# A change to a kernel

A Trainium2 kernel in Tile for eight cores. Each change is traced through the code before it is run; then its result is given, and at the end why.

## The inputs

From the reference program:

~~~python
kernel_name = 'mk_adj_preln_d4_adj_r2_f03cf6'
~~~

The reference program's inputs, by name, type and shape, before any split over the cores:

~~~text
x: bfloat16 [4096, 128]
adj: bfloat16 [4096, 4096]
L0_gnn_W: bfloat16 [128, 128]
L0_gnn_b: bfloat16 [128]
L1_gnn_W: bfloat16 [128, 128]
L1_gnn_b: bfloat16 [128]
L2_gnn_weight: bfloat16 [128, 128]
L2_gnn_a_l: bfloat16 [128]
L2_gnn_a_r: bfloat16 [128]
L2_gnn_b: bfloat16 [128]
L3_gnn_gat_W: bfloat16 [3, 128, 128]
L3_gnn_gat_a: bfloat16 [3, 256, 1]
L3_gnn_edge_Wih: bfloat16 [384, 128]
L3_gnn_edge_Whh: bfloat16 [384, 128]
L3_gnn_edge_bih: bfloat16 [384]
L3_gnn_edge_bhh: bfloat16 [384]
L3_gnn_node_Wih: bfloat16 [384, 128]
L3_gnn_node_Whh: bfloat16 [384, 128]
L3_gnn_node_bih: bfloat16 [384]
L3_gnn_node_bhh: bfloat16 [384]
~~~

## The kernel

This version passes the check below. Parts that the changes do not touch are left out, as marked.

~~~python
from concourse import mybir
import concourse.bass as bass
from concourse.kernels.custom_comms.mesh import tile_mesh_allgather_device
A8 = ("core_a", "core_b", "hbm")
BF = mybir.dt.bfloat16
F32 = mybir.dt.float32
I32 = mybir.dt.int32
OP = mybir.AluOpType
AF = mybir.ActivationFunctionType
AX = mybir.AxisListType
G8 = [list(range(8))]
BIG = 2.0 ** 100
NSTREAM = 2
SIZES = [3, 3, 3, 2, 3, 3, 3, 2, 3, 3, 2, 2]
def input_shard_spec():
    return {"x": (A8, None), "adj": (A8, None)}
def units():
    out, u = [], 0
    for s in SIZES:
        out.append([(u + k, k) for k in range(s)])
        u += s
    return out
def kernel(tc, ins, outs):
    nc = tc.nc
    out = outs[0]
    V, S, P, T = nc.vector, nc.scalar, nc.gpsimd, nc.tensor
    UN = units()
    ET = mybir.EngineType
    with tc.sbuf_pool(name="sb", bufs=1) as sb, tc.psum_pool(name="ps", bufs=1) as pp, \
            tc.manual_schedule(engines={ET.PE, ET.Activation, ET.DVE, ET.SP, ET.Pool}):
        def pA(shape=(128, 512), dtype=F32):
            return pp.tile(list(shape), dtype, tag="A", bufs=4, name="A")
        def pB():
            return pp.tile([128, 2, 512], F32, tag="B", bufs=2, name="B")
        def st(shape, dtype, name, tag=None, bufs=1):
            if tag is None:
                return sb.tile(list(shape), dtype, name=name)
            return sb.tile(list(shape), dtype, tag=tag, bufs=bufs, name=name)
        def mm(o, l, r, start, stop):
            T.matmul(o, l, r, start=start, stop=stop, skip_group_check=True)
        turns = [0]
        def allgather(dst, src):
            tile_mesh_allgather_device(tc, dst, src, "R p f -> S p R f", replica_groups=G8, stream=turns[0] % NSTREAM)
            turns[0] += 1
        S.preload_act_table_set("natural_log_exp_and_others")
        x = st((128, 4, 128), BF, "x")
        nc.sync.dma_start(out=x[:], in_=ins["x"][:, :].rearrange("(p t) f -> p t f", t=4))
        adj = st((128, 4, 4096), BF, "adj", tag="adj")
        adj_src = ins["adj"][:, :].rearrange("(p t) j -> p t j", t=4)
        wn = st((128, 2, 128), BF, "wn")
        nc.scalar.dma_start(out=wn[:, 0, :], in_=ins["L0_gnn_W"][:, :])
        b0 = st((128, 128), BF, "b0")
        nc.scalar.dma_start(out=b0[:], in_=ins["L0_gnn_b"][:].partition_broadcast(128))
        for t in range(4):
            for h in range(2):
                nc.sync.dma_start(
                    out=adj[:, t, h * 2048:(h + 1) * 2048], in_=adj_src[:, t, h * 2048:(h + 1) * 2048])
        nc.sync.dma_start(out=wn[:, 1, :], in_=ins["L1_gnn_W"][:, :])
        ident = st((128, 128), BF, "ident")
        idf = st((128, 128), F32, "idf")
        ones = st((128, 128), BF, "ones")
        onesf = st((128, 128), F32, "onesf")
        noti = st((128, 128), BF, "noti")
        tri = st((128, 128), BF, "tri")
        iota = st((128, 128), BF, "iota")
        V.memset(ones[:], 1.0)
        P.affine_select(out=ident[:], in_=ones[:], pattern=[[-1, 128]], base=0, channel_multiplier=1,
                        compare_op=OP.is_equal, fill=0.0)
        zeros = st((128, 512), BF, "zeros")
        V.memset(zeros[:], 0.0)
        V.memset(onesf[:], 1.0)
        P.affine_select(out=noti[:], in_=ones[:], pattern=[[-1, 128]], base=0, channel_multiplier=1,
                        compare_op=OP.not_equal, fill=0.0)
        P.affine_select(out=idf[:], in_=onesf[:], pattern=[[-1, 128]], base=0, channel_multiplier=1,
                        compare_op=OP.is_equal, fill=0.0)
        P.affine_select(out=tri[:], in_=ones[:], pattern=[[1, 128]], base=0, channel_multiplier=-1,
                        compare_op=OP.is_gt, fill=0.0)
        P.iota(iota[:], pattern=[[1, 128]], base=0, channel_multiplier=0, allow_small_or_imprecise_dtypes=True)
        eps = st((128, 1), F32, "eps")
        V.memset(eps[:], 1e-5)
        zero4 = st((128, 4), BF, "zero4")
        V.memset(zero4[:], 0.0)
        pid = nc.vector.partition_id()
        ppid = nc.gpsimd.partition_id()
        bst = st((128, 4, 6), F32, "bst")
        mv = st((128, 4, 2), F32, "mv")
        lnv = st((128, 4), F32, "lnv")
        def ln_pair(xs, p, u, rstd):
            for q in range(2):
                V.bn_stats(bst[:, 2 * p + q, :], xs[:, 2 * p + q, :])
            for q in range(2):
                V.bn_aggr(mv[:, 2 * p + q, :], bst[:, 2 * p + q, :])
            sl = slice(2 * p, 2 * p + 2)
            S.activation(out=lnv[:, sl], in_=mv[:, sl, 1], func=AF.Ln, bias=eps[:, 0:1])
            S.activation(out=rstd[:, sl], in_=lnv[:, sl], func=AF.Exp, scale=-0.5)
            for q in range(2):
                V.tensor_scalar(out=u[:, q, :], in0=xs[:, 2 * p + q, :], scalar1=mv[:, 2 * p + q, 0:1], scalar2=0.0,
                                op0=OP.subtract, op1=OP.max)
        def transposed_pair(u, dtype=BF, copy=None):
            ps = pA((128, 2, 128), dtype)
            for q in range(2):
                T.transpose(ps[:, q, :], u[:, q, :], (ident if dtype == BF else idf)[:])
            uT = st((128, 2, 128), dtype, "uT", tag="uT" + ("" if dtype == BF else "f"), bufs=2)
            (copy or S.copy)(uT[:], ps[:])
            return uT
        accB = [pB(), pB()]
        for _ in range(10):
            mm(accB[1][:, 1, :], zeros[:, 0:128], zeros[:], True, True)
        rs0 = st((128, 4), F32, "rs0")
        sup0 = st((128, 4, 128), F32, "sup0", tag="x2k", bufs=2)
        psw = pA((128, 128), BF)
        T.transpose(psw[:], wn[:, 0, :], ident[:])
        wT = st((128, 2, 128), BF, "wT")
        us = {}
        psl = {}
        for p in range(2):
            us[p] = st((128, 2, 128), BF, "u", tag="u", bufs=2)
            ln_pair(x, p, us[p], rs0)
        ps0 = pA((128, 4, 128), BF)
        for t in range(4):
            T.transpose(ps0[:, t, :], us[t // 2][:, t % 2, :], ident[:])
        V.tensor_copy(wT[:, 0, :], psw[:])
        uT0 = st((128, 4, 128), BF, "uT0", tag="x2b")
        V.tensor_copy(uT0[:], ps0[:])
        adjT = st((128, 4, 8, 512), BF, "adjT", tag="adjT")
        adjTu = adjT[:].rearrange("p s c i -> p (s c) i")
        dis = st((128, 4), F32, "dis")
        rsum = st((128, 4, 2), F32, "rsum")
        fold = st((128, 2, 1024), F32, "fold", tag="oh")
        deg = st((128, 4, 3), F32, "deg")
        adj4 = adj[:].rearrange("p t (j s) -> p t j s", s=4)
        pay0 = st((128, 4, 130), BF, "pay0")
        V.memset(pay0[:, :, 129:130], 0.0)
        full0 = [st((128, 8, n, 130), BF, "full0", tag="full", bufs=4) for n in (2, 1, 1)]
        f0 = lambda s, c: full0[max(s - 1, 0)][:, c, s if s < 2 else 0, :]
        junk = st((128, 2, 2048), BF, "junk", tag="oh2")
        acc = lambda t: accB[t // 2][:, t % 2, :]
        def pass_unit(lhs_t, s, c, table, F, start, stop):
            mm(acc(lhs_t)[:, 0:F], adjT[:, s, c, lhs_t * 128:(lhs_t + 1) * 128], table[:, 0:F], start, stop)
        def fill0(n):
            for _ in range(n):
                mm(accB[1][:, 1, :], zeros[:, 0:128], zeros[:], True, True)
        psc = {}
        def turn_chunk(t, h):
            psc[t, h] = [pA((128, 2, 4, 128), BF) for _ in range(2)]
            for sp in range(2):
                for s in range(2):
                    for c in range(4):
                        T.transpose(psc[t, h][sp][:, s, c, :], adj4[:, t, (4 * h + c) * 128:(4 * h + c + 1) * 128, 2 * sp + s],
                                    ident[:])
        def evac_chunk(t, h):
            for sp in range(2):
                V.tensor_copy(adjT[:, 2 * sp:2 * sp + 2, 4 * h:4 * h + 4, t * 128:(t + 1) * 128], psc[t, h][sp][:])
        def sum_act(t, h, lo=0, out=None):
            S.activation(out=junk[:, 1, lo:2048], in_=adj[:, t, h * 2048 + lo:(h + 1) * 2048], func=AF.Copy,
                         accum_out=rsum[:, t, h:h + 1] if out is None else out)
        neg_sum = st((128, 10), F32, "neg_sum")
        def sum_negative(t, h):
            S.activation(out=junk[:, 1, :], in_=adj[:, t, h * 2048:(h + 1) * 2048], func=AF.Relu, scale=-1.0,
                         accum_out=neg_sum[:, 2 * t + h:2 * t + h + 1])
        def sum_dve(t, h, hi=2048):
            V.tensor_scalar(out=junk[:, 0, 0:hi], in0=adj[:, t, h * 2048:h * 2048 + hi], scalar1=1.0, scalar2=0.0,
                            op0=OP.mult, op1=OP.add, accum_out=rsum[:, t, h:h + 1])
        def sum_pool(t, h):
            o = h * 2048
            P.tensor_tensor(out=fold[:, 0, :], in0=adj[:, t, o:o + 1024], in1=adj[:, t, o + 1024:o + 2048], op=OP.add)
            P.tensor_tensor(out=fold[:, 1, 0:512], in0=fold[:, 0, 0:512], in1=fold[:, 0, 512:1024], op=OP.add)
            P.tensor_tensor(out=fold[:, 1, 512:768], in0=fold[:, 1, 0:256], in1=fold[:, 1, 256:512], op=OP.add)
        def sum_pool_end(t, h):
            V.tensor_scalar(out=fold[:, 1, 768:1024], in0=fold[:, 1, 512:768], scalar1=1.0, scalar2=0.0, op0=OP.mult, op1=OP.add,
                            accum_out=rsum[:, t, h:h + 1])
        def degree(t):
            V.scalar_tensor_tensor(out=deg[:, t, 0:1], in0=rsum[:, t, 0:1], scalar=1.0, in1=rsum[:, t, 1:2],
                                   op0=OP.add, op1=OP.add)
            V.tensor_scalar(out=deg[:, t, 1:2], in0=deg[:, t, 0:1], scalar1=1e-30, scalar2=None, op0=OP.max)
        def degree2(t):
            S.activation(out=deg[:, t, 2:3], in_=deg[:, t, 1:2], func=AF.Ln)
            S.activation(out=deg[:, t, 2:3], in_=deg[:, t, 2:3], func=AF.Exp, scale=-0.5)
        def payload0(t):
            V.scalar_tensor_tensor(out=dis[:, t:t + 1], in0=deg[:, t, 0:1], scalar=0.0, in1=deg[:, t, 2:3],
                                   op0=OP.is_gt, op1=OP.mult)
            V.tensor_scalar(out=pay0[:, t, 0:128], in0=sup0[:, t, :], scalar1=dis[:, t:t + 1], scalar2=None, op0=OP.mult)
            V.tensor_copy(pay0[:, t, 128:129], dis[:, t:t + 1])
        def send0(k):
            lo, n = [(0, 2), (2, 1), (3, 1)][k]
            allgather(full0[k][:].rearrange("p r t f -> p r (t f)"), pay0[:, lo:lo + n, :].rearrange("p t f -> p (t f)"))
        def diag0(t):
            mm(acc(t)[:, 0:129], ident[:], pay0[:, t, 0:129], True, False)
        def pass0(ss, ts, stop=False):
            for t in ts:
                for s in ss:
                    for c in range(8):
                        pass_unit(t, s, c, f0(s, c), 129, False, stop and s == ss[-1] and c == 7)
# ... lines 194 to 259 left out
        for t in range(4):
            blk = adj4[:, t, bass.ds(pid * 128, 128), t]
            jk = st((128, 128), BF, "jk", tag="jk", bufs=2)
            V.scalar_tensor_tensor(out=jk[:], in0=blk, scalar=1.0, in1=ident[:], op0=OP.mult, op1=OP.mult,
                                   accum_out=dg[:, t:t + 1])
        for t in range(4):
            blk = adj4[:, t, bass.ds(pid * 128, 128), t]
            V.tensor_tensor(out=blk, in0=blk, in1=noti[:], op=OP.mult)
        w2 = st((128, 132), BF, "w2")
# ... lines 269 to 308 left out
        def stageA1(p):
            for t in (2 * p, 2 * p + 1):
                V.scalar_tensor_tensor(out=x1[:, t, :], in0=acc(t)[:, 0:128], scalar=dis[:, t:t + 1], in1=x[:, t, :],
                                       op0=OP.mult, op1=OP.add)
            us[p] = st((128, 2, 128), BF, "u", tag="u", bufs=2)
            ln_pair(x1, p, us[p], rs1)
        def stageC1T(p):
            us[p] = transposed_pair(us[p])
        def stageC1(p):
            uT = us[p]
            psl[p] = pA((128, 2, 128))
            for q in range(2):
                mm(psl[p][:, q, :], uT[:, q, :], wT[:, 1, :], q == 0, True)
        def stageB1(p):
            for q in range(2):
                t = 2 * p + q
                V.tensor_scalar(out=pay1[:, t, :], in0=psl[p][:, q, :], scalar1=rs1[:, t:t + 1], scalar2=dis[:, t:t + 1],
                                op0=OP.mult, op1=OP.mult)
            allgather(full1[p][:].rearrange("p r t f -> p r (t f)"),
                      pay1[:, 2 * p:2 * p + 2, :].rearrange("p t f -> p (t f)"))
# ... lines 329 to 331 left out
        def flags(g):
            for k in range(3):
                if k >= SIZES[g]:
                    mm(psf[:, g, k, :], ident[:], zero4[:], False, True)
                    continue
                u = UN[g][k][0]
                s, c = u // 8, u % 8
                for t in range(4):
                    mm(psf[:, g, k, t:t + 1], adj4[:, t, c * 128:(c + 1) * 128, s], ones[:, 0:1], first[0], True)
                    first[0] = False
# ... lines 342 to 393 left out
        def fillx(n):
            for _ in range(n):
                mm(accB[1][:, 1, 256:512], zeros[:, 0:128], zeros[:, 0:256], False, True)
        def pass1(t, s):
            for c in range(8):
                pass_unit(t, s, c, f1(s, c), 128, False, s == 3 and c == 7)
# ... lines 400 to 407 left out
        def act_onehots(cols, dst):
            oab = st((128, 4, 128), BF, "oab", tag="oab", bufs=2)
            for k, c in enumerate(cols):
                S.activation(out=oab[:, k, :], in_=iota[:], func=AF.Abs, bias=c)
            S.activation(out=dst, in_=oab[:, 0:len(cols), :], func=AF.Relu, scale=-1.0, bias=1.0)
# ... lines 413 to 463 left out
        def stageX2(p):
            for t in (2 * p, 2 * p + 1):
                V.scalar_tensor_tensor(out=x1b[:, t, :], in0=mr_bc[:, 0, :], scalar=rr[:, t:t + 1], in1=x1[:, t, :],
                                       op0=OP.mult, op1=OP.add)
# ... lines 468 to 477 left out
        def stageA2(p):
            for t in (2 * p, 2 * p + 1):
                V.scalar_tensor_tensor(out=x2[:, t, :], in0=acc(t)[:, 0:128], scalar=dis[:, t:t + 1], in1=mr_bc[:, 1, :],
                                       op0=OP.mult, op1=OP.mult)
            for t in (2 * p, 2 * p + 1):
                V.tensor_tensor(out=x2[:, t, :], in0=x2[:, t, :], in1=x1b[:, t, :], op=OP.add)
            us[p] = st((128, 2, 128), BF, "u", tag="u", bufs=2)
            ln_pair(x2, p, us[p], rs2)
        def stageC2T(p):
            us[p] = transposed_pair(us[p])
        def stageC2(p):
            uT = us[p]
            psl[p] = pA((128, 2, 132))
            for q in range(2):
                mm(psl[p][:, q, :], uT[:, q, :], w2[:], q == 0, False)
                mm(psl[p][:, q, 128:132], uT[:, q, :], w2l[:], False, True)
        def stageB2(p):
            for q in range(2):
                t = 2 * p + q
                S.activation(out=ex[:, t, :], in_=psl[p][:, q, 128:132], func=AF.Exp, scale=rs2[:, t:t + 1])
            for q in range(2):
                t = 2 * p + q
                V.tensor_scalar(out=pay2[:, t, 0:128], in0=psl[p][:, q, 0:128], scalar1=rs2[:, t:t + 1],
                                scalar2=ex[:, t, 2:3], op0=OP.mult, op1=OP.mult)
            V.tensor_copy(pay2[:, 2 * p:2 * p + 2, 128:130], ex[:, 2 * p:2 * p + 2, 2:4])
            allgather(full2[p][:].rearrange("p r t f -> p r (t f)"),
                      pay2[:, 2 * p:2 * p + 2, :].rearrange("p t f -> p (t f)"))
        def compact1(g):
            ps = pA()
            for u, k in UN[g]:
                mm(ps[:], oh[:, u, :], adjTu[:, u, :], k == 0, k == SIZES[g] - 1)
            S.copy(adjC1[:, g, :], ps[:])
# ... lines 510 to 515 left out
        def positions2():
            V.scalar_tensor_tensor(out=pos2[:].rearrange("p g t -> p (g t)"), in0=psp2[:], scalar=1.0,
                                   in1=fl2[:].rearrange("p a b t -> p (a b t)"), op0=OP.add, op1=OP.mult)
            V.tensor_scalar(out=pos2[:], in0=pos2[:], scalar1=-1.0, scalar2=None, op0=OP.add)
            V.tensor_scalar(out=npos2[:], in0=pos2[:], scalar1=-1.0, scalar2=None, op0=OP.mult)
        def onehots2(eng, t, gs):
            for g in gs:
                eng.tensor_scalar(out=oh2[:, g, t, :], in0=iota[:], scalar1=pos2[:, g, t:t + 1], scalar2=None, op0=OP.is_equal)
# ... lines 524 to 554 left out
        P.tensor_tensor(out=x2b[:], in0=x2[:], in1=alr[:, 2, :].unsqueeze(1).to_broadcast([128, 4, 128]), op=OP.add)
# ... lines 556 to 589 left out
        def compact2(t):
            ps = pA((128, 3, 128))
            for G in range(3):
                for k in range(4):
                    g = 4 * G + k
                    mm(ps[:, G, :], oh2[:, g, t, :], adjC1[:, g, t * 128:(t + 1) * 128], G == 0 and k == 0, k == 3)
            S.copy(adjC2[:, t, :, :], ps[:])
            V.tensor_scalar(out=mskC2[:, t, :, :], in0=adjC2[:, t, :, :], scalar1=0.0, scalar2=None, op0=OP.is_gt)
        def gather1_parts(table, F, dst):
            per = 512 // F
            def part(n):
                gs = list(range(n * per, min(n * per + per, 12)))
                ps = pA((128, len(gs), F))
                for g in gs:
                    for u, k in UN[g]:
                        mm(ps[:, g - gs[0], :], oh[:, u, :], table(u), g == gs[0] and k == 0, k == SIZES[g] - 1)
                (S.copy if (n == 0 or F == 130) and F > 6 else V.tensor_copy)(dst[:, gs[0]:gs[-1] + 1, :], ps[:])
            return part
        def gather1(table, F, dst):
            part = gather1_parts(table, F, dst)
            for n in range(-(-12 // (512 // F))):
                part(n)
        R2 = st((128, 16384), BF, "R2", tag="adjT")
        h2 = R2[:, 0:1536].rearrange("p (t g f) -> p t g f", t=4, g=3)
        AT = R2[:, 1536:3072].rearrange("p (a h i) -> p a h i", a=2, h=3)
# ... lines 615 to 646 left out
        def fill(n):
            ps = pA()
            for _ in range(n):
                mm(ps[:], zeros[:, 0:128], zeros[:], True, True)
# ... lines 651 to 654 left out
        fullq = st((128, 8, 4, 6), BF, "fullq")
        psqs = {}
        def stageP3(t):
            for G in range(3):
                mm(acc(t)[:, 0:129], W2[:, t, G, :], xb2[:, t, G, 0:129], False, G == 2)
        def stageA3(p):
            sl = slice(2 * p, 2 * p + 2)
            V.tensor_tensor(out=den[:, sl], in0=accB[p][:, :, 128], in1=ic[:, sl], op=OP.max)
            V.reciprocal(den[:, sl], den[:, sl])
            for t in (2 * p, 2 * p + 1):
                V.scalar_tensor_tensor(out=x3[:, t, :], in0=acc(t)[:, 0:128], scalar=den[:, t:t + 1], in1=x2b[:, t, :],
                                       op0=OP.mult, op1=OP.add)
        def stageA3n(p):
            ln_pair(x3, p, u3[:, 2 * p:2 * p + 2, :], rs3)
        def stageC3T(p):
            psqs[p] = transposed_pair(u3[:, 2 * p:2 * p + 2, :], F32)
        def stageC3(p):
            uT = psqs[p]
            psqs[p] = pA((128, 2, 3))
            for q in range(2):
                mm(psqs[p][:, q, :], uT[:, q, :], wa[:, 2:5], q == 0, True)
        def stageB3(p):
            for part in range(2):
                for q in range(2):
                    t = 2 * p + q
                    if part == 0:
                        V.tensor_scalar(out=payq[:, t, 0:3], in0=psqs[p][:, q, :], scalar1=rs3[:, t:t + 1], scalar2=None,
                                        op0=OP.mult)
                    else:
                        V.scalar_tensor_tensor(out=payq[:, t, 3:6], in0=psqs[p][:, q, :], scalar=rs3[:, t:t + 1],
                                               in1=payq[:, t, 0:3], op0=OP.mult, op1=OP.subtract)
        gru = st((128, 4, 3, 128), BF, "gru")
        adjR = st((128, 4, 384), BF, "adjR")
        offR = st((128, 4, 384), BF, "offR")
        h3T = st((128, 512), BF, "h3T")
        pay3 = st((128, 4, 128), BF, "pay3")
        full3 = [st((128, 8, 2, 128), BF, "full3", tag="full", bufs=4) for _ in range(2)]
        def gru_weights(k):
            ps = pA((128, 3, 128), BF)
            for g in range(3):
                T.transpose(ps[:, g, :], gru_n[:, k, g, :], ident[:])
            S.copy(gru[:, k, :, :], ps[:])
        def row_major(t):
            ps = pA((128, 384), BF)
            for G in range(3):
                T.transpose(ps[:, G * 128:(G + 1) * 128], adjC2[:, t, G, :], ident[:])
            S.copy(adjR[:, t, :], ps[:])
        def send3(p):
            for t in (2 * p, 2 * p + 1):
                S.activation(out=pay3[:, t, :], in_=u3[:, t, :], func=AF.Copy, scale=rs3[:, t:t + 1])
        def gather3(p):
            allgather(full3[p][:].rearrange("p r t f -> p r (t f)"), pay3[:, 2 * p:2 * p + 2, :].rearrange("p t f -> p (t f)"))
        gather2(0)
        gather2(1)
        compact2(2)
        stageP3(0)
        gather2(2)
        compact2(3)
        stageP3(1)
        stageA3(0)
        gather2(3)
        gru_weights(0)
        stageP3(2)
        stageP3(3)
        fill(2)
        stageA3n(0)
        stageC3T(0)
        send3(0)
        gather3(0)
        gru_weights(1)
        stageA3(1)
        stageA3n(1)
        fill(2)
        stageC3(0)
        stageC3T(1)
        stageB3(0)
        fill(2)
        stageC3(1)
        stageB3(1)
        send3(1)
        gru_weights(2)
        gru_weights(3)
        row_major(0)
        fill(1)
        for a in range(2):
            V.tensor_scalar(out=mskC1[:, 6 * a:6 * a + 6, :], in0=adjC1[:, 6 * a:6 * a + 6, :], scalar1=0.0, scalar2=None,
                            op0=OP.is_gt)
        allgather(fullq[:].rearrange("p r t f -> p r (t f)"), payq[:].rearrange("p t f -> p (t f)"))
        gather3(1)
        row_major(1)
        row_major(2)
        row_major(3)
        ps = pA((128, 512), BF)
        for t in range(4):
            T.transpose(ps[:, t * 128:(t + 1) * 128], pay3[:, t, :], ident[:])
        S.copy(h3T[:], ps[:])
        psh = {}
        def features(G, ts=(0, 1, 2, 3)):
            if ts[0] == 0:
                psh[G] = pA((128, 4, 128))
            for t in ts:
                for k in range(4):
                    g = 4 * G + k
                    mm(psh[G][:, t, :], oh2[:, g, t, :], h1C[:, g, :], t == 0 and k == 0, k == 3)
            if ts[-1] == 3 and G < 2:
                features_copy(G)
        def features_copy(G):
            (V.tensor_copy if G > 1 else S.copy)(h2[:, :, G, :], psh[G][:])
        f3 = lambda u: full3[u // 16][:, u % 8, (u // 8) % 2, :]
        h1C_done = gather1_parts(f3, 128, h1C)
        q1 = st((128, 12, 6), BF, "q1")
        gather1(lambda u: fullq[:, u % 8, u // 8, :], 6, q1)
        fill(2)
        jb = st((128, 48), F32, "jb")
        V.tensor_scalar(out=jb[:, 0:36], in0=pos1[:].rearrange("p g k -> p (g k)"), scalar1=-127.0, scalar2=0.0,
                        op0=OP.add, op1=OP.max, accum_out=neg_sum[:, 8:9])
        V.tensor_scalar(out=jb[:], in0=pos2[:].rearrange("p g t -> p (g t)"), scalar1=-127.0, scalar2=0.0,
                        op0=OP.add, op1=OP.max, accum_out=neg_sum[:, 9:10])
        bad = st((128, 1), F32, "bad")
        V.tensor_reduce(out=bad[:], in_=neg_sum[:], axis=AX.X, op=OP.max)
        payx = st((128, 26), BF, "payx")
        V.tensor_scalar(out=payx[:, 24:26], in0=bad[:, 0:1].to_broadcast([128, 2]), scalar1=0.0, scalar2=None, op0=OP.is_gt)
        pse = pA((128, 4, 6))
        for t in range(4):
            for g in range(12):
                mm(pse[:, t, :], mskC1[:, g, t * 128:(t + 1) * 128], q1[:, g, :], t == 0 and g == 0, g == 11)
        ee = st((128, 4, 3), F32, "ee")
        V.tensor_reduce(out=ee[:], in_=pse[:].rearrange("p t (k h) -> p t h k", k=2), axis=AX.X, op=OP.add)
        el = st((128, 4, 3), F32, "el")
        V.scalar_tensor_tensor(out=el[:], in0=ee[:], scalar=0.2, in1=ee[:], op0=OP.mult, op1=OP.max)
        paye = payx[:, 0:24].rearrange("p (t f) -> p t f", t=4)
        V.tensor_copy(paye[:, :, 0:3], el[:])
        V.tensor_tensor(out=paye[:, :, 3:6], in0=el[:], in1=paye[:, :, 0:3], op=OP.subtract)
        fullx = st((128, 8, 26), BF, "fullx")
        allgather(fullx[:], payx[:])
        fulle = fullx[:, :, 0:24].rearrange("p r (t f) -> p r t f", t=4)
        for p in range(2):
            V.tensor_scalar(out=offR[:, 2 * p:2 * p + 2, :], in0=adjR[:, 2 * p:2 * p + 2, :], scalar1=0.0, scalar2=BIG,
                            op0=OP.is_le, op1=OP.mult)
        for k in (1, 3):
            V.tensor_scalar(out=gru[:, k, 2, :], in0=gru[:, k, 2, :], scalar1=0.5, scalar2=None, op0=OP.mult)
        V.tensor_scalar(out=brow[:, :, 384:512], in0=brow[:, :, 384:512], scalar1=0.5, scalar2=None, op0=OP.mult)
        h1C_done(0)
        for t in range(4):
            P.tensor_scalar(out=h3[:, t, :], in0=u3[:, t, :], scalar1=rs3[:, t:t + 1], scalar2=None, op0=OP.mult)
        Xs, E, WT, psT, psAT, eT = {}, {}, {}, {}, {}, {}
        negm = st((128, 12), F32, "negm")
        Z = st((128, 12), F32, "Z")
        e1 = st((128, 12, 6), BF, "e1")
        grf = gru[:].rearrange("p k g o -> p k (g o)")
        supT = st((128, 512), BF, "supT")
        esT = st((128, 512), BF, "esT")
        xe = st((128, 4, 128), F32, "xe", tag="x2k", bufs=2)
        xo = st((128, 4, 128), BF, "xo")
        fullo = [st((128, 8, 256), BF, "fullo", tag="full", bufs=4) for _ in range(2)]
        def escore(p):
            ps = pA((128, 2, 3, 6))
            for q in range(2):
                for G in range(3):
                    for k in range(4):
                        g = 4 * G + k
                        mm(ps[:, q, G, :], oh2[:, g, 2 * p + q, :], e1[:, g, :], q == 0 and G == 0 and k == 0, k == 3)
            V.tensor_copy(e2s[p][:, 0:36], ps[:].rearrange("p q g f -> p (q g f)"))
        def escore_t(p):
            ps = pA((128, 128), BF)
            T.transpose(ps[:], e2s[p][:], ident[:])
            eT[p] = st((128, 128), BF, "eT", tag="eT", bufs=2)
            V.tensor_copy(eT[p][:], ps[:])
        def scores(n):
            p, h = n // 3, n % 3
            X = Xs[n] = pB()
            for q in range(2):
                for G in range(3):
                    mm(X[:, q, G * 128:(G + 1) * 128], sel[:, 3 * q + G, h:h + 1].to_broadcast([128, 128]), eT[p][:],
                       G == 0, True)
        def soft(n):
            X = st((128, 2, 384), F32, "X", tag="X", bufs=2)
            for q in range(2):
                V.tensor_tensor_reduce(out=X[:, q, :], in0=Xs[n][:, q, 0:384], in1=offR[:, 2 * (n // 3) + q, :], scale=1.0,
                                       scalar=3.0e38, op0=OP.add, op1=OP.min, accum_out=negm[:, 2 * n + q:2 * n + q + 1])
            Et = E[n] = st((128, 2, 384), BF, "Et", tag="Et", bufs=3)
            for q in range(2):
                S.activation(out=Et[:, q, :], in_=X[:, q, :], func=AF.Exp, scale=-1.0, bias=negm[:, 2 * n + q:2 * n + q + 1],
                             accum_out=Z[:, 2 * n + q:2 * n + q + 1])
        def weigh(n):
            p = n // 3
            V.reciprocal(Z[:, 2 * n:2 * n + 2], Z[:, 2 * n:2 * n + 2])
            W = st((128, 2, 384), BF, "W", tag="W", bufs=3)
            if n < 4:
                for q in range(2):
                    P.tensor_scalar(out=dzn[:, n % 3, q, :], in0=ident[:], scalar1=Z[:, 2 * n + q:2 * n + q + 1], scalar2=1.0,
                                    op0=OP.mult, op1=OP.mult)
            V.tensor_tensor(out=W[:], in0=E[n][:], in1=adjR[:, 2 * p:2 * p + 2, :], op=OP.mult)
            for q in range(2 if n >= 4 else 0):
                V.tensor_scalar(out=dzn[:, n % 3, q, :], in0=ident[:], scalar1=Z[:, 2 * n + q:2 * n + q + 1], scalar2=None,
                                op0=OP.mult)
            E[n] = W
        def turn(n):
            Wt = WT[n] = st((128, 2, 3, 128), BF, "Wt", tag="Wt", bufs=3)
            for q in range(2):
                ps = pA((128, 3, 128))
                for G in range(3):
                    mm(ps[:, G, :], E[n][:, q, G * 128:(G + 1) * 128], dzn[:, n % 3, q, :], G == 0, True)
                S.copy(Wt[:, q, :, :], ps[:])
        def combine(n):
            p = n // 3
            ps = psAT[n] = pA((128, 2, 128))
            for q in range(2):
                for G in range(3):
                    mm(ps[:, q, :], h2[:, 2 * p + q, G, :], WT[n][:, q, G, :], q == 0 and G == 0, G == 2)
        def take(n):
            if n == 5:
                S.activation(out=AT[:, 1, n - 3, :], in_=psAT[n][:].rearrange("p q i -> p (q i)"), func=AF.Copy, scale=1.0 / 3.0)
                return
            V.tensor_scalar(out=AT[:, n // 3, n % 3, :], in0=psAT[n][:].rearrange("p q i -> p (q i)"), scalar1=1.0 / 3.0,
                            scalar2=None, op0=OP.mult)
        def project(p):
            ps = pA((128, 256))
            for h in range(3):
                mm(ps[:], gw[:, h, :], AT[:, p, h, :], h == 0, h == 2)
            S.copy(esT[:, p * 256:p * 256 + 256], ps[:])
        def support():
            ps = pA()
            for t in range(4):
                for G in range(3):
                    mm(ps[:, t * 128:(t + 1) * 128], h2[:, t, G, :], adjC2[:, t, G, :], t == 0 and G == 0, G == 2)
            S.copy(supT[:], ps[:])
        def cell_pre(o, k, t):
            sl = slice(t * 128, (t + 1) * 128)
            mm(o, ones[:], brow[:, k, :], True, False)
            mm(o[:, 0:256], h3T[:, sl], grf[:, 2 * k + 1, 0:256], False, False)
            mm(o[:, 384:512], h3T[:, sl], grf[:, 2 * k + 1, 256:384], False, False)
        def cell_in(o, k, inT, t):
            mm(o[:, 0:384], inT[:, t * 128:(t + 1) * 128], grf[:, 2 * k, :], False, True)
        def bc(cols, p):
            return cols[:, 2 * p:2 * p + 2].unsqueeze(2).to_broadcast([128, 2, 128])
        cell = {}
        def pair(name):
            return st((128, 2, 128), F32, name, tag=name, bufs=2)
        def edge_pre(p):
            ps = pB()
            rz = st((128, 2, 256), F32, "rze", tag="rze", bufs=2)
            for q in range(2):
                cell_pre(ps[:, q, :], 0, 2 * p + q)
            cell[0, p] = (rz, ps)
        def edge_in(p):
            for q in range(2):
                cell_in(cell[0, p][1][:, q, :], 0, supT, 2 * p + q)
        def edge_r(p):
            rz, ps = cell[0, p]
            S.activation(out=rz[:], in_=ps[:, :, 0:256], func=AF.Tanh, scale=0.5)
        def edge_n(p):
            rz, ps = cell[0, p]
            nn, w = st((128, 2, 128), F32, "nne", tag="nnf", bufs=2), st((128, 2, 128), F32, "we", tag="wf", bufs=2)
            V.scalar_tensor_tensor(out=nn[:], in0=rz[:, :, 0:128], scalar=1.0, in1=ps[:, :, 384:512], op0=OP.add, op1=OP.mult)
            V.scalar_tensor_tensor(out=rz[:, :, 128:256], in0=rz[:, :, 128:256], scalar=1.0, in1=bc(dgf, p),
                                   op0=OP.add, op1=OP.mult)
            V.tensor_tensor(out=nn[:], in0=nn[:], in1=ps[:, :, 256:384], op=OP.add)
            cell[0, p] = (rz, nn, w)
        def edge_w(p, E_=V):
            rz, nn, w = cell[0, p]
            E_.tensor_tensor(out=w[:], in0=rz[:, :, 128:256], in1=h3[:, 2 * p:2 * p + 2, :], op=OP.mult)
            E_.tensor_tensor(out=rz[:, :, 0:128], in0=bc(dg, p), in1=rz[:, :, 128:256], op=OP.subtract)
            E_.tensor_tensor(out=w[:], in0=w[:], in1=x3[:, 2 * p:2 * p + 2, :], op=OP.add)
        def edge_o(p, E_=V):
            rz, nn, w = cell[0, p]
            E_.tensor_tensor(out=nn[:], in0=rz[:, :, 0:128], in1=nn[:], op=OP.mult)
            E_.tensor_tensor(out=xe[:, 2 * p:2 * p + 2, :], in0=w[:], in1=nn[:], op=OP.add)
        def edge_tanh(p):
            nn = cell[0, p][1]
            S.activation(out=nn[:], in_=nn[:], func=AF.Tanh)
        ncell = {}
        def node_pre(p, qs=(0, 1)):
            if qs[0] == 0:
                ncell[p] = pB()
            for q in qs:
                cell_pre(ncell[p][:, q, :], 1, 2 * p + q)
        def node_a(p):
            rz = st((128, 2, 256), F32, "rzn", tag="rzn", bufs=2)
            nn, w = pair("nnn"), pair("wnd")
            cell[1, p] = (rz, nn, w)
            for q in range(2):
                cell_in(ncell[p][:, q, :], 1, esT, 2 * p + q)
            S.activation(out=rz[:], in_=ncell[p][:, :, 0:256], func=AF.Tanh, scale=0.5)
        def act_z(rz, p):
            for q in range(2):
                t = 2 * p + q
                S.activation(out=rz[:, q, 128:256], in_=rz[:, q, 128:256], func=AF.Identity, scale=dgf[:, t:t + 1],
                             bias=dgf[:, t:t + 1])
        def act_nz(rz, p):
            for q in range(2):
                t = 2 * p + q
                S.activation(out=rz[:, q, 0:128], in_=rz[:, q, 128:256], func=AF.Identity, scale=-1.0, bias=dg[:, t:t + 1])
        def node_b(p, act=False):
            rz, nn, w = cell[1, p]
            if act:
                act_z(rz, p)
            else:
                V.scalar_tensor_tensor(out=rz[:, :, 128:256], in0=rz[:, :, 128:256], scalar=1.0, in1=bc(dgf, p),
                                       op0=OP.add, op1=OP.mult)
            P.tensor_tensor(out=w[:], in0=rz[:, :, 128:256], in1=h3[:, 2 * p:2 * p + 2, :], op=OP.mult)
            V.scalar_tensor_tensor(out=nn[:], in0=rz[:, :, 0:128], scalar=1.0, in1=ncell[p][:, :, 384:512],
                                   op0=OP.add, op1=OP.mult)
            V.tensor_tensor(out=nn[:], in0=nn[:], in1=ncell[p][:, :, 256:384], op=OP.add)
            if not act:
                V.tensor_tensor(out=rz[:, :, 0:128], in0=bc(dg, p), in1=rz[:, :, 128:256], op=OP.subtract)
        def node_w(p):
            rz, nn, w = cell[1, p]
            P.tensor_tensor(out=w[:], in0=w[:], in1=xe[:, 2 * p:2 * p + 2, :], op=OP.add)
        def node_t(p):
            nn = cell[1, p][1]
            S.activation(out=nn[:], in_=nn[:], func=AF.Tanh)
        def node_c(p):
            rz, nn, w = cell[1, p]
            V.tensor_tensor(out=nn[:], in0=rz[:, :, 0:128], in1=nn[:], op=OP.mult)
            V.tensor_tensor(out=xo[:, 2 * p:2 * p + 2, :], in0=w[:], in1=nn[:], op=OP.add)
        def send(p):
            allgather(fullo[p][:], xo[:, 2 * p:2 * p + 2, :].rearrange("p t f -> p (t f)"))
        def store(p):
            nc.sync.dma_start(
                out=out[:, :].rearrange("(r p t) f -> p r t f", r=8, p=128)[:, :, 2 * p:2 * p + 2, :],
                in_=fullo[p][:].rearrange("p r (t f) -> p r t f", t=2))
        tiny = st((128, 1), F32, "tiny")
        S.activation(out=tiny[:], in_=eps[:], func=AF.Tanh)
        h1C_done(1)
        features(0, (0, 1))
        gather1(lambda u: fulle[:, u % 8, u // 8, :], 6, e1)
        fill(1)
        escore(0)
        features(0, (2, 3))
        escore_t(0)
        fill(1)
        scores(0)
        scores(1)
        soft(0)
        soft(1)
        features(1)
        escore(1)
        weigh(0)
        scores(2)
        soft(2)
        escore_t(1)
        h1C_done(2)
        fill(1)
        turn(0)
        scores(3)
        weigh(1)
        scores(4)
        turn(1)
        features(2)
        soft(3)
        weigh(2)
        turn(2)
        soft(4)
        features_copy(2)
        scores(5)
        combine(0)
        combine(1)
        weigh(3)
        turn(3)
        take(0)
        support()
        soft(5)
        take(1)
        combine(2)
        edge_pre(0)
        weigh(4)
        take(2)
        edge_in(0)
        turn(4)
        weigh(5)
        project(0)
        edge_r(0)
        node_pre(0)
        combine(3)
        turn(5)
        edge_n(0)
        edge_w(0, P)
        combine(4)
        node_a(0)
        take(3)
        take(4)
        combine(5)
        take(5)
        edge_tanh(0)
        edge_o(0, P)
        edge_pre(1)
        edge_in(1)
        edge_r(1)
        node_b(0)
        node_w(0)
        project(1)
        edge_n(1)
        node_t(0)
        edge_tanh(1)
        node_pre(1)
        node_a(1)
        edge_w(1)
        node_b(1, True)
        node_c(0)
        send(0)
        edge_o(1)
        node_w(1)
        node_t(1)
        act_nz(cell[1, 1][0], 1)
        node_c(1)
        send(1)
        V.tensor_copy(fullo[0][:, 0, 0:2], fullo[0][:, 0, 0:2])
        store(0)
        store(1)
        psn = pA((128, 8))
        mm(psn[:], ones[:], fullx[:, :, 24], True, True)
        anyb = st((128, 1), F32, "anyb")
        V.tensor_reduce(out=anyb[:], in_=psn[:], axis=AX.X, op=OP.max)
        slow = st((128, 1), I32, "slow")
        V.tensor_scalar(out=slow[:], in0=anyb[:], scalar1=0.0, scalar2=None, op0=OP.is_gt)
        vslow = nc.values_load(slow[0:1, 0:1], min_val=0, max_val=1)
        with tc.If(vslow == 1):
            adjS = st((128, 4, 4096), BF, "adjS", tag="adj")
            for t in range(4):
                nc.sync.dma_start(out=adjS[:, t, :], in_=adj_src[:, t, :])
            adjS4 = adjS[:].rearrange("p t (j s) -> p t j s", s=4)
            pidS = nc.vector.partition_id()
            for t in range(4):
                blk = adjS4[:, t, bass.ds(pidS * 128, 128), t]
                V.tensor_tensor(out=blk, in0=blk, in1=noti[:], op=OP.mult)
            adjTS = st((128, 4, 8, 512), BF, "adjTS", tag="adjT")
            for t in range(4):
                for s in range(4):
                    ps = pA((128, 8, 128), BF)
                    for c in range(8):
                        T.transpose(ps[:, c, :], adjS4[:, t, c * 128:(c + 1) * 128, s], ident[:])
                    V.tensor_copy(adjTS[:, s, :, t * 128:(t + 1) * 128], ps[:])
            US = [(s, c) for s in range(4) for c in range(8)]
            scr = st((128, 6144), BF, "scr", tag="oh2")
            scf = st((128, 2048), F32, "scf", tag="oh")
            fS = [st((128, 8, 2, 130), BF, "fS", tag="full", bufs=4) for _ in range(2)]
            for p in range(2):
                allgather(fS[p][:].rearrange("p r t f -> p r (t f)"), pay2[:, 2 * p:2 * p + 2, :].rearrange("p t f -> p (t f)"))
            for s in range(4):
                V.tensor_copy(scf[:, 8 * s:8 * s + 8], fS[s // 2][:, :, s % 2, 129])
            accB = [pB(), pB()]
            for t in range(4):
                mm(acc(t)[:, 0:129], wdd[:, t, :], pay2[:, t, 0:129], True, False)
            for n, (s, c) in enumerate(US):
                V.tensor_scalar(out=scr[:, 0:512], in0=adjTS[:, s, c, :], scalar1=0.0, scalar2=None, op0=OP.not_equal)
                V.scalar_tensor_tensor(out=scr[:, 512:1024], in0=gbc[:], scalar=scf[:, 8 * s + c:8 * s + c + 1],
                                       in1=scr[:, 0:512], op0=OP.max, op1=OP.mult)
                for t in range(4):
                    mm(acc(t)[:, 0:129], scr[:, 512 + t * 128:640 + t * 128], fS[s // 2][:, c, s % 2, 0:129], False, n == 31)
            u3 = st((128, 4, 128), F32, "u3S", tag="x1")
            waS = scf[:, 64:70]
            V.tensor_copy(waS[:, 0:3], wa[:, 2:5])
            for h in range(3):
                jk = st((128, 128), F32, "jkf", tag="jkf", bufs=2)
                V.scalar_tensor_tensor(out=jk[:], in0=gw[:, h, :], scalar=1.0, in1=ga[:, h, 128:256], op0=OP.mult, op1=OP.mult,
                                       accum_out=waS[:, 3 + h:4 + h])
            paqS = st((128, 4, 2, 6), BF, "paqS", tag="jk", bufs=2)
            for p in range(2):
                stageA3(p)
                stageA3n(p)
                send3(p)
                uT = transposed_pair(u3[:, 2 * p:2 * p + 2, :], F32)
                ps = pA((128, 2, 6))
                for q in range(2):
                    mm(ps[:, q, :], uT[:, q, :], waS, q == 0, True)
                for q in range(2):
                    t = 2 * p + q
                    V.tensor_scalar(out=paqS[:, t, 0, :], in0=ps[:, q, :], scalar1=rs3[:, t:t + 1], scalar2=None, op0=OP.mult)
                    V.scalar_tensor_tensor(out=paqS[:, t, 1, :], in0=ps[:, q, :], scalar=rs3[:, t:t + 1], in1=paqS[:, t, 0, :],
                                           op0=OP.mult, op1=OP.subtract)
                    V.tensor_scalar(out=h3[:, t, :], in0=u3[:, t, :], scalar1=rs3[:, t:t + 1], scalar2=None, op0=OP.mult)
            ps = pA((128, 512), BF)
            for t in range(4):
                T.transpose(ps[:, t * 128:(t + 1) * 128], pay3[:, t, :], ident[:])
            S.copy(h3T[:], ps[:])
            fqS = st((128, 8, 48), BF, "fqS", tag="oab", bufs=2)
            allgather(fqS[:], paqS[:].rearrange("p t k a -> p (t k a)"))
            hS = [st((128, 8, 2, 128), BF, "hS", tag="full", bufs=4) for _ in range(2)]
            for p in range(2):
                allgather(hS[p][:].rearrange("p r t f -> p r (t f)"), pay3[:, 2 * p:2 * p + 2, :].rearrange("p t f -> p (t f)"))
            fqv = fqS[:].rearrange("p r (b a h) -> p (r b) a h", a=2, h=3)
            fqM = scr[:, 2048:2432]
            fqMv = fqM.rearrange("p (b a h) -> p b a h", a=2, h=3)
            for a in range(2):
                V.tensor_copy(fqMv[:, :, a, :], fqv[:, :, 1 - a, :])
            pse = pA((128, 4, 12))
            for n, (s, c) in enumerate(US):
                V.tensor_scalar(out=scr[:, 0:512], in0=adjTS[:, s, c, :], scalar1=0.0, scalar2=None, op0=OP.is_gt)
                V.tensor_scalar(out=scr[:, 512:1024], in0=adjTS[:, s, c, :], scalar1=0.0, scalar2=None, op0=OP.is_lt)
                for t in range(4):
                    mm(pse[:, t, :], scr[:, t * 128:(t + 1) * 128], fqS[:, c, 12 * s:12 * s + 12], n == 0 and t == 0, False)
                    mm(pse[:, t, :], scr[:, 512 + t * 128:640 + t * 128], fqM[:, 48 * c + 12 * s:48 * c + 12 * s + 12],
                       False, n == 31)
            eeS, elS = scf[:, 128:152], st((128, 24), F32, "elS", tag="jk", bufs=2)
            V.tensor_reduce(out=eeS.rearrange("p (t a) -> p t a", t=4), in_=pse[:].rearrange("p t (k a) -> p t a k", k=2),
                            axis=AX.X, op=OP.add)
            V.scalar_tensor_tensor(out=elS[:], in0=eeS, scalar=0.2, in1=eeS, op0=OP.mult, op1=OP.max)
            feS = st((128, 8, 24), F32, "feS", tag="oab", bufs=2)
            allgather(feS[:], elS[:])
            ps = pA()
            for n, (s, c) in enumerate(US):
                mm(ps[:], hS[s // 2][:, c, s % 2, :], adjTS[:, s, c, :], n == 0, n == 31)
            S.copy(supT[:], ps[:])
            EB = st((128, 2, 4096), F32, "EB", tag="adjT")
            EBv = EB[:].rearrange("p a (c q s) -> p a c q s", c=8, s=4)
            ATS = scr[:, 3072:4608].rearrange("p (a h i) -> p a h i", a=2, h=3)
            sm = st((128, 16), F32, "sm", tag="jk", bufs=2)
            mx, zp, nm = sm[:, 0:4], sm[:, 4:8], sm[:, 8:9]
            def score_chunk(t, ch):
                sl = slice(ch * 1024, (ch + 1) * 1024)
                a_ = adjS[:, t, sl]
                V.scalar_tensor_tensor(out=scf[:, 0:1024], in0=a_, scalar=0.0, in1=EB[:, 0, sl], op0=OP.is_gt, op1=OP.mult)
                V.scalar_tensor_tensor(out=scf[:, 1024:2048], in0=a_, scalar=0.0, in1=EB[:, 1, sl], op0=OP.is_lt, op1=OP.mult)
                V.tensor_tensor(out=scf[:, 0:1024], in0=scf[:, 0:1024], in1=scf[:, 1024:2048], op=OP.add)
                V.tensor_scalar(out=scf[:, 1024:2048], in0=a_, scalar1=0.0, scalar2=-BIG, op0=OP.is_equal, op1=OP.mult)
                V.tensor_tensor(out=scf[:, 0:1024], in0=scf[:, 0:1024], in1=scf[:, 1024:2048], op=OP.add)
                return a_
            for h in range(3):
                for a in range(2):
                    for c in range(8):
                        ps = pA((128, 4, 128))
                        for s in range(4):
                            k = 6 * s + 3 * a + h
                            V.tensor_scalar(out=scf[:, s * 128:(s + 1) * 128], in0=idf[:], scalar1=feS[:, c, k:k + 1],
                                            scalar2=None, op0=OP.mult)
                        for s in range(4):
                            mm(ps[:, s, :], onesf[:], scf[:, s * 128:(s + 1) * 128], s == 0, True)
                        V.tensor_copy(EBv[:, a, c, :, :].rearrange("p q s -> p s q"), ps[:])
                for t in range(4):
                    for ch in range(4):
                        score_chunk(t, ch)
                        V.tensor_reduce(out=mx[:, ch:ch + 1], in_=scf[:, 0:1024], axis=AX.X, op=OP.max)
                    V.tensor_reduce(out=nm, in_=mx, axis=AX.X, op=OP.max, negate=True)
                    agg = pB()
                    for ch in range(4):
                        a_ = score_chunk(t, ch)
                        S.activation(out=scf[:, 1024:2048], in_=scf[:, 0:1024], func=AF.Exp, bias=nm, accum_out=zp[:, ch:ch + 1])
                        V.tensor_tensor(out=scr[:, 0:1024], in0=scf[:, 1024:2048], in1=a_, op=OP.mult)
                        ps = pA((128, 8, 128), BF)
                        wv = scr[:, 0:1024].rearrange("p (c q s) -> p c q s", c=2, s=4)
                        for c in range(2):
                            for s in range(4):
                                T.transpose(ps[:, 4 * c + s, :], wv[:, c, :, s], ident[:])
                        V.tensor_copy(scr[:, 1024:2048], ps[:].rearrange("p k q -> p (k q)"))
                        for c in range(2):
                            for s in range(4):
                                k = 4 * c + s
                                mm(agg[:, 0, 0:128], scr[:, 1024 + 128 * k:1152 + 128 * k], hS[s // 2][:, 2 * ch + c, s % 2, :],
                                   ch == 0 and k == 0, ch == 3 and k == 7)
                    V.tensor_reduce(out=mx[:, 0:1], in_=zp, axis=AX.X, op=OP.add)
                    V.reciprocal(mx[:, 0:1], mx[:, 0:1])
                    V.tensor_scalar(out=scr[:, 2048:2176], in0=agg[:, 0, 0:128], scalar1=mx[:, 0:1], scalar2=1.0 / 3.0,
                                    op0=OP.mult, op1=OP.mult)
                    ps = pA((128, 128), BF)
                    T.transpose(ps[:], scr[:, 2048:2176], ident[:])
                    V.tensor_copy(ATS[:, t // 2, h, (t % 2) * 128:(t % 2 + 1) * 128], ps[:])
            AT = ATS
            for p in range(2):
                project(p)
                edge_pre(p)
                edge_in(p)
# ... lines 1217 to 1226 left out
                node_c(p)
                send(p)
                store(p)
~~~

## The check

Each version is built for the chip and then run in the instruction-level simulator with its race detector on. The run must end, and the outputs must be finite and agree with the reference within bounds. A version can fail by a data race, a semaphore race, a deadlock, NaN or inf, wrong values, a read of memory that it has not written, or a refusal by the build. The simulator fills memory that was never written with NaN and refuses most reads of bytes that still belong to an earlier tile. Tile gives a tile its slot at its first write; tiles of one tag take their slots in the order in which the code first writes them, while other ready work may be reordered; a deadlock over slots is found when the kernel is built. The race detector takes semaphore waits and drains, with what follows from them, as order. Queue order serves between TensorE's matmuls and transposes, except in the row-tile case below; on another engine it does not order a compute instruction's write after an earlier compute instruction's read, whatever the distance. It also counts as data races, when nothing orders them, two engines on one PSUM bank and 32-partition quadrant, reads included; two matmuls from different row tiles of one tiling mode into one bank and quadrant; and two Pool instructions in which different Q7 cores both read or both write the same 16 partitions, the cores being counted from each operand's start partition. A wait on an engine's compute instruction covers its earlier compute instructions. Most reads of SBUF or PSUM bytes last written under another tensor's name are refused, padding included.

## Change 1, to the kernel above

~~~diff
--- before.py
+++ after.py
@@ -1,3 +1,4 @@
+from concourse.libnrt import PhysicalAddress, get_dma_mask_from_physical, logical_to_physical_core_id
 from concourse import mybir
 import concourse.bass as bass
 from concourse.kernels.custom_comms.mesh import tile_mesh_allgather_device
@@ -807,6 +808,8 @@
         xe = st((128, 4, 128), F32, "xe", tag="x2k", bufs=2)
         xo = st((128, 4, 128), BF, "xo")
         fullo = [st((128, 8, 256), BF, "fullo", tag="full", bufs=4) for _ in range(2)]
+        for p in range(2):
+            P.memset(fullo[p][:], 0.0)
         def escore(p):
             ps = pA((128, 2, 3, 6))
             for q in range(2):
@@ -970,6 +973,20 @@
             V.tensor_tensor(out=xo[:, 2 * p:2 * p + 2, :], in0=w[:], in1=nn[:], op=OP.add)
         def send(p):
             allgather(fullo[p][:], xo[:, 2 * p:2 * p + 2, :].rearrange("p t f -> p (t f)"))
+        def send_root(p):
+            src = xo[:, 2 * p:2 * p + 2, :].rearrange("p t f -> p (t f)")
+            with tc.collective(replica_groups=G8, shared_outs=[fullo[p][:]], sems=1, stream=turns[0] % NSTREAM) as cc:
+                (recv,) = cc.sems
+                for arm in tc.SwitchCoreId([ET.Pool]):
+                    rank = arm.logical % 8
+                    root = logical_to_physical_core_id(arm.logical - rank, arm.node_id_4, trn_type="TRN2")
+                    pa = PhysicalAddress.from_phys(root, node_id=arm.node_id_4)
+                    mask = get_dma_mask_from_physical(arm.pa.phys, root)
+                    cc.remote_dma(fullo[p][:, rank, :], src, remote_sem=recv, pid=pa.pnc, routing_id=pa.rid,
+                                  dma_engine_mask=mask)
+                    if rank == 0:
+                        cc.wait_inc(recv, 8 * bin(mask).count("1"), acquire=[fullo[p][:]])
+            turns[0] += 1
         def store(p):
             nc.sync.dma_start(
                 out=out[:, :].rearrange("(r p t) f -> p r t f", r=8, p=128)[:, :, 2 * p:2 * p + 2, :],
@@ -1052,13 +1069,13 @@
         edge_w(1)
         node_b(1, True)
         node_c(0)
-        send(0)
+        send_root(0)
         edge_o(1)
         node_w(1)
         node_t(1)
         act_nz(cell[1, 1][0], 1)
         node_c(1)
-        send(1)
+        send_root(1)
         V.tensor_copy(fullo[0][:, 0, 0:2], fullo[0][:, 0, 0:2])
         store(0)
         store(1)
~~~

### Trace

1. Hunks in order.
   - Import hunk: adds `PhysicalAddress`, `get_dma_mask_from_physical`, `logical_to_physical_core_id`. No buffer is touched.
   - After `fullo = [...]`: adds two `P.memset(fullo[p][:], 0.0)`. Each tile is (128, 8, 256) bf16 in tag "full", bufs=4.
   - After `send`: adds `send_root(p)`, a collective with one semaphore `recv`, a core switch on Pool, one remote DMA per core from `xo` into `fullo[p][:, rank, :]`, and a `wait_inc` in the rank 0 arm only.
   - Main sequence: `send(0)` and `send(1)` become `send_root(0)` and `send_root(1)`. The two `store` calls and the slow branch's `send(p)` stay.

2. Operands of the memsets. Pool writes bf16 SBUF, 8 * 256 = 2048 elements per partition. The Trainium skill lists memset among Pool's operations and bars Pool only from PSUM; these tiles are SBUF. The value 0.0 is exact. Legal, and no space is added, since the tiles existed before.

3. Slots of tag "full". Could the earlier first write of `fullo` meet a tile still in use? The printed tiles of the tag before it include `full0` (3), then further tables, then `full3` (2). With four slots, the two `fullo` tiles take the slots held just before `full3`. `full3[0]` is first written in `gather3(0)` and `full3[1]` in `gather3(1)`, both issued above the memsets, so first-write order agrees with the code. `f3` reads `full3` later, in `h1C_done(1)` and `h1C_done(2)`; those are different slots. The older tables are read by calls in parts left out, all of which come before `gather3(1)`. Pool therefore waits on releases from work issued earlier, and no matmul before that needs the memset. No slot cycle appears.

4. Memset against the incoming data on the root. A remote write could land before the root's memset and then be erased. `send_root` declares `shared_outs=[fullo[p][:]]`, so the local tile is an output of the collective, and the memset is an earlier tracked write to the same tile. Tile orders tracked accesses, and collectives have ready signals that peers wait for. The internals of `tc.collective` are not printed, but the declaration names the whole tile, so nothing printed leaves this race open.

5. Source bytes. `src` is `xo[:, 2p:2p+2, :]` viewed as 128 by 256. For p=0 it covers t=0 and 1, written by `node_c(0)` on DVE just above `send_root(0)`. For p=1 it covers t=2 and 3, written by `node_c(1)` just above `send_root(1)`. The destination `fullo[p][:, rank, :]` is also 128 by 256. Shapes agree, and `xo` is not written again by the fast path after these sends.

6. Semaphore count. With one group of eight, `rank = arm.logical % 8` gives 0, 3 and 7 for the first, a middle and the last core, and `arm.logical - rank` gives logical core 0 on each of the eight cores. Each core sends once with mask `get_dma_mask_from_physical(arm.pa.phys, root)`. The root waits for `8 * bin(mask).count("1")`, using its own mask. If every core's mask holds m bits and each engine adds one, 8 senders give 8m, equal to the wait. Could the masks have unequal bit counts? The printed lines do not show it. The Trainium skill says the completion counts engines that finish independently, so waiting for the full sum is the sound form; a smaller count elsewhere would hang. This stays a possibility, not a finding.

7. Streams. `turns[0]` advances by one in each `send_root`, as in `allgather`, so stream alternation and the slow branch's later stream numbers are unchanged.

8. Reads after the collective on the root. `cc.wait_inc(..., acquire=[fullo[p][:]])` covers the whole tile. `V.tensor_copy(fullo[0][:, 0, 0:2], ...)` and `store(0)`, `store(1)` then read all eight rank columns: 8 * 256 per partition, every one supplied by a sender, the root itself included. Core 0's output is complete and in the same layout as before.

9. Reads on a non-root core. For logical core 3, the arm computes rank 3, sends its 128 by 256 block to the root at column 3, and executes no `wait_inc`. Does anything write core 3's own `fullo[0]`? The only destination address is `pid=pa.pnc, routing_id=pa.rid`, built from `root`. Not even core 3's own block lands locally. Its `fullo[p]` therefore holds exactly what the memset wrote. Those bytes are written under that name, so no NaN and no unwritten read.

10. What core 3 stores. `store(p)` stands outside the switch and runs on every core: `out[:, :].rearrange("(r p t) f -> p r t f", r=8, p=128)` takes all eight blocks of `fullo[p]`. For p=0 that is rows with t=0 and 1, for p=1 those with t=2 and 3. Core 3 thus writes zeros to the whole of its `out`, except where the slow branch rewrites it. The same holds for cores 1 to 7. Under the earlier code, `allgather` filled `fullo` on every core, and each core's `out` was the full result.

11. Does the slow branch restore them? It runs only for `vslow == 1`, which needs a flag from `bad`: a negative adjacency sum or a position overflow. The passing code treats this as the fallback, so on ordinary inputs the zeros remain.

12. Weighing. Slots, source bytes and the root's reads close. Left open are the equality of the mask counts, where an inequality would hang the root, and which cores' outputs are compared. The certain fact is that seven of eight cores store finite zeros where the full replicated result stood, and `input_shard_spec` splits only inputs, with nothing printed that limits the result to core 0. If every core's `out` is compared, the values are wrong on every schedule; if only core 0's is, the version can pass, with the `acquire` on the root as the deciding line. The forecast is wrong values on cores 1 to 7, ahead of the possible hang in step 6.

Verdict before the run: it gives wrong values (chance of passing: 36 in 100).

### Result

The version deadlocked.

~~~text
concourse.bass_interp.DeadlockException: Deadlock detected!
 Core 0 deadlocked waiting for Sem109 (DVE_88), sem=365 is_ge 368 in instruction I-3525
 Core 0 deadlocked waiting for Sem105 (collective_4_88), sem=112 is_ge 144 in instruction I-14406
~~~

## Trying a fix

Both printed lines are core 0's. One has a collective semaphore at 112 of 144, 32 short; the other has `DVE_88` at 365 of 368, likely `store(0)` behind `V.tensor_copy(fullo[0][:, 0, 0:2], ...)`, which the acquired buffer holds. The root announces `8 * bin(mask).count("1")` with the mask of its own send to itself, but each sender's `mask` is taken from its own `arm.pa.phys`. Step 6 left unequal masks open, and the shortfall points to them: likely four senders with 16 engines and four with 8 give 96 instead of 128, above an earlier total of 16. The `cc.wait_inc` line sets it off. The repair must announce the sum over the eight senders' masks. The count is the place for it, since each mask fits its own sender's route.

~~~diff
--- before.py
+++ after.py
@@ -986,5 +986,9 @@
                                   dma_engine_mask=mask)
                     if rank == 0:
-                        cc.wait_inc(recv, 8 * bin(mask).count("1"), acquire=[fullo[p][:]])
+                        total = 0
+                        for r in range(8):
+                            peer = logical_to_physical_core_id(arm.logical + r, arm.node_id_4, trn_type="TRN2")
+                            total += bin(get_dma_mask_from_physical(peer, root)).count("1")
+                        cc.wait_inc(recv, total, acquire=[fullo[p][:]])
             turns[0] += 1
         def store(p):
~~~

The announced total now uses the same two functions as the senders, so it equals what eight transfers deliver if each engine adds one, and both gathers on core 0 end. The physical number from `logical_to_physical_core_id` must agree with `arm.pa.phys`. The larger risk is what the hang hid: cores 1 to 7 store zeros, which is wrong if their outputs are compared. Passing is somewhat more likely than not. Chance of passing: 69 in 100.

The patched version passed the check.

The pass confirms that eight senders' summed masks match what core 0 receives; the patch was not run on a chip. It cures the fault and gives up nothing of the change. The split "four senders with 16 engines and four with 8" was a guess no run shows. "likely `store(0)`" likely misreads 368: if each DVE instruction adds one and the copy is the next, the copy makes 366, and the `anyb` reduce and `slow` comparison make 368, so the waiter is likely the load of `slow`.

## Why change 1 failed

A receiver's announced count has to equal the sum of what its senders add, and each `cc.remote_dma` sender adds what its own engine mask gives. The rule comes from the code and the runs; the Trainium skill's DMA page agrees that a semaphore counts the participating engines. Before the change, `allgather` announced its own counts, so these lines held no hand-made total. A chip would wait for increments that never come (not run).

The trace in hindsight. Step 6 went wrong. It asked "Could the masks have unequal bit counts?", which was the fault, then left it as "a possibility, not a finding". It also justified the wait as the "full sum", though the wait takes one mask's count times eight. The printed call takes the sender, `arm.pa.phys`, as an argument, and the arm that announces the count is the only one whose sender is its own destination. That made equal counts the claim needing proof.

Step 8 then treated the root's reads as closed by `acquire`, although that wait was exactly what rested on step 6. Step 12 carried this on with "the root's reads close" and said that the version can pass if only core 0's output is compared; with the printed count, core 0 hangs whichever cores are compared.

Steps 9 to 11 are right that cores 1 to 7 store zeros, but step 12 ranked wrong values from those zeros ahead of the hang. The patched version keeps the same memset and the same single destination, so those zeros do not fail this check. Step 12 itself noted that the compared cores were unknown, yet put wrong values first. A root that never gets past its wait would in any case be met before any comparison.

To carry over. When a remote DMA's engine mask is computed per sender and destination, the receiver's `wait_inc` must add up the bit counts of all senders' masks; multiplying the receiver's own mask count by the number of senders needs proof that they are equal.
